# A change to a kernel

A Trainium2 kernel in raw Bass. Each change is traced through the code before it is run; then its result is given, and at the end why.

## The inputs

From the reference program:

~~~python
kernel_name = 'mk_prb_d2_jaxref_r8_fa9b73'
~~~

The reference program's inputs, by name, type and shape:

~~~text
L0_attn_x: float32 [4, 1024, 128]
L0_attn_Wqkv: float32 [128, 384]
L0_attn_bqkv: float32 [384]
L0_attn_Wout: float32 [128, 128]
L0_attn_bout: float32 [128]
L0_ffn_wqkv: float32 [24, 128]
L0_ffn_w1: float32 [8, 704, 128]
L0_ffn_w2: float32 [8, 128, 352]
L1_attn_W_in: float32 [128, 512]
L1_attn_conv_k: float32 [4, 128, 256]
L1_attn_conv_b: float32 [256]
L1_attn_W_x: float32 [256, 96]
L1_attn_W_dt: float32 [64, 256]
L1_attn_b_dt: float32 [256]
L1_attn_A_log: float32 [256, 16]
L1_attn_D: float32 [256]
L1_attn_W_out: float32 [256, 128]
L1_ffn_w_gate: float32 [352, 128]
L1_ffn_w_up: float32 [352, 128]
L1_ffn_w_down: float32 [128, 352]
~~~

## The kernel

This version passes the check below. Parts that the changes do not touch are left out, as marked.

~~~python
from contextlib import ExitStack
import numpy as np
import concourse.bass as bass
from concourse import mybir
F32 = mybir.dt.float32
BF16 = mybir.dt.bfloat16
I32 = mybir.dt.int32
U32 = mybir.dt.uint32
ALU = mybir.AluOpType
ACT = mybir.ActivationFunctionType
AX = mybir.AxisListType
P = 128
B, N = 4, 1024
TILES = N // P
HALF = N // 2
HEADS, DH = 16, 8
BAND = 64
NPAD = N + 2 * BAND
SETS = 4
HPS = HEADS // SETS
EXPERTS, F = 8, 352
CH = [(0, 128), (128, 128), (256, 96)]
DI, NST, DTR, TAPS = 256, 16, 64, 4
BLK = 16
# ... lines 25 to 29 left out
def program(nc, x, Wqkv, bqkv, Wout, bout, wr, w1, w2, W_in, conv_k, conv_b, W_x, W_dt, b_dt, A_log, Dp, W_out,
# ... lines 31 to 33 left out
    with ExitStack() as ctx:
# ... lines 35 to 40 left out
        wqkv_s = sb("wqkv_s", [P, 3 * P])
        wout_s = sb("wout_s", [P, SETS, P])
        wrT = sb("wrT", [P, 3 * EXPERTS])
        win_s = sb("win_s", [P, 2 * DI])
        conv_s = sb("conv_s", [P, TAPS, DI])
        wdt_in = sb("wdt_in", [P, 2, DTR])
        wbc_in = sb("wbc_in", [P, 2, 3, 2 * NST])
        wdt_s = sb("wdt_s", [DTR, DI])
# ... lines 49 to 57 left out
        bqk = sb("bqk", [P, 2])
        bv_b = sb("bv_b", [P, P])
        bo_b = sb("bo_b", [P, P])
        cb_s = sb("cb_s", [P, 2])
        bdt_s = sb("bdt_s", [P, 2])
# ... lines 63 to 66 left out
        one_s = sb("one_s", [P, 1])
        x0 = sb("x0", [P, TILES, P])
        x1 = sb("x1", [P, TILES, P])
        xq = sb("xq", [P, TILES, P])
        xnT = sb("xnT", [P, NPAD])
        qs = [sb(f"qs{s}", [P, HPS, N], BF16) for s in range(2)]
        ks = [sb(f"ks{s}", [P, HPS, NPAD], BF16) for s in range(2)]
        vaug = sb("vaug", [P, TILES + 1, HEADS, DH + 1])
# ... lines 75 to 77 left out
        delta = sb("delta", [P, 2, N])
        du = sb("du", [P, 2, N])
        bcp = sb("bcp", [96, N], BF16)
# ... lines 81 to 108 left out
        with ExitStack() as sec:
            x_in = sb("x_in", [P, TILES, P], F32, sec)
            xn = [sb(f"xn{k}", [P, TILES, P], F32, sec) for k in range(2)]
            xnT1 = sb("xnT1", [P, N], F32, sec)
# ... lines 113 to 116 left out
            xs = [sb(f"xs{g}", [P, TAPS - 1 + N], F32, sec) for g in range(2)]
            dtr = sb("dtr", [DTR, N], F32, sec)
            bc = sb("bc", [96, N], F32, sec)
            bch = sb("bch", [96, N], BF16, sec)
            tqx = sb("tqx", [P, N], F32, sec)
            full = sb("full", [P, N], F32, sec)
# ... lines 123 to 125 left out
            pr = sb("pr", [P, TILES, EXPERTS, EXPERTS], F32, sec)
# ... lines 127 to 132 left out
            amx = sb("amx", [P, TILES * P // BLK], F32, sec)
            rix = sb("rix", [P, TILES * P // BLK], F32, sec)
# ... lines 135 to 147 left out
        def bank(i, n=1):
            return ps[:, i:i + n, :].rearrange("p a b -> p (a b)")
        S = {name: sem(name) for name in SIGNALS}
# ... lines 151 to 172 left out
        def quantise(dve, chain, src, v, t, am, ri, n, least):
            v3 = v.rearrange("p (n k) -> p n k", k=BLK)
            src3 = src.rearrange("p (n k) -> p n k", k=BLK)
            am3, ri3 = am.unsqueeze(2).broadcast_to([P, n, BLK]), ri.unsqueeze(2).broadcast_to([P, n, BLK])
            chain(dve.tensor_reduce(am, src3, AX.X, ALU.max, apply_absolute_value=True))
            chain(dve.tensor_scalar(am, am, 1.0 / 6.0, least, ALU.mult, ALU.max))
            chain(dve.reciprocal(ri, am))
            chain(dve.tensor_tensor(v3, src3, ri3, ALU.mult))
            chain(dve.tensor_scalar(t.bitcast(I32), v.bitcast(I32), 0x7F800000, None, ALU.bitwise_and))
            chain(dve.tensor_scalar(t, t, 1.0, 1.5 * 2.0 ** 22, ALU.max, ALU.mult))
            chain(dve.scalar_tensor_tensor(out=v, in0=v, scalar=1.0 - 2.0 ** -24, in1=t, op0=ALU.mult, op1=ALU.add))
            chain(dve.tensor_tensor(v, v, t, ALU.subtract))
            chain(dve.tensor_tensor(v3, v3, am3, ALU.mult))
        @block.sync
        def _(sp):
            ctx.enter_context(nc.allow_non_contiguous_dma(reason="biases and per-channel constants, a few KB"))
            n = 0
            for dst, src in (
                (wqkv_s[:, :], Wqkv), (win_s[:, :], W_in), (conv_s[:, :, :], conv_k.rearrange("t i o -> i t o")),
                (wdt_in[:, :, :], W_x[:, 0:DTR].rearrange("(h p) c -> p h c", p=P)),
                (wdt_s[:, :], W_dt), (wo2_s[:, :, :], W_out.rearrange("(h p) c -> p h c", p=P)),
                (bqk[:, :], bqkv[0:2 * P].rearrange("(a p) -> p a", p=P)),
                (bv_b[:, :], bqkv[2 * P:3 * P].unsqueeze(0).broadcast_to([P, P])),
                (bo_b[:, :], bout.unsqueeze(0).broadcast_to([P, P])),
                (cb_s[:, :], conv_b.rearrange("(a p) -> p a", p=P)), (bdt_s[:, :], b_dt.rearrange("(a p) -> p a", p=P)),
# ... lines 198 to 204 left out
            ) + tuple((wbc_in[:, :, r, :], W_x[:, DTR:].rearrange("(h p) c -> p h c", p=P)) for r in range(3)):
# ... lines 206 to 208 left out
            for h in range(HPS):
                sp.dma_start(wout_s[32 * h:32 * h + DH, :, :], Wout.rearrange("(s h c) n -> h c s n", h=HPS, c=DH)[h]).then_inc(S["w_in"], 16)
# ... lines 211 to 223 left out
            for s in range(2):
                k3 = ks[s]
                sp.dma_start(qs[s][R_VALID:R_VALID + 1, :, :], ones_row[0:1, 0:HPS * N].rearrange("o (h t) -> o h t", h=HPS)).then_inc(S["rowdma"], 16)
# ... lines 227 to 230 left out
            def stack(a, s):
                for j in range(3):
                    src = parts_d[a, j, s * HPS * DH:(s + 1) * HPS * DH, :].rearrange("(h c) t -> c h t", c=DH)
                    for r in range(3):
                        row = (j * 3 + r if a == 0 else r * 3 + j) * DH
                        dst = qs[s % 2][row:row + DH, :, :] if a == 0 else ks[s % 2][row:row + DH, :, BAND:BAND + N]
# ... lines 237 to 289 left out
        def _(pool):
# ... lines 291 to 303 left out
            c(pool.affine_select(out=mask_q[:, :], in_=mask_q[:, :], compare_op=ALU.is_ge, fill=NEG, base=2 * BAND,
# ... lines 305 to 312 left out
            c(pool.memset(one_s[:, :], 1.0))
# ... lines 314 to 319 left out
            c(pool.memset(xnT[:, :], 0.0))
            c(pool.memset(vaug[:, :, :, DH:DH + 1], 1.0))
# ... lines 322 to 328 left out
            pool.memset(r3[:, :, 0:BAND], NEG)
            pool.memset(r3[:, :, BAND + N:NPAD], NEG).then_inc(S["rowset"], 1)
            for name, k in CREDIT.items():
                pool.sem_inc(S[name], k)
            def C(b0, b1):
# ... lines 334 to 336 left out
                if b0 is not None:
                    for a in range(2):
                        pool.wait_ge(S["hi_r"], b0 * 2 + a + 1)
                        pool.tensor_tensor(rest[:, :], full[:, :], part[:, 0, :], ALU.subtract).then_inc(S["rest1_r"], 1)
                        pool.wait_ge(S["mid_r"], b0 * 2 + a + 1)
                        pool.tensor_tensor(part[:, 2, :], rest[:, :], part[:, 1, :], ALU.subtract).then_inc(S["lo_r"], 1)
                    pool.wait_ge(S["lo_r"], b0 * 2 + 2)
            def M(b0, b1):
                if b1 is None:
                    return
                with pool.Fori(0, 2) as tb:
                    w = b1 * 2 + tb
                    def product(n_, g):
# ... lines 350 to 353 left out
                        pool.tensor_tensor(dBu[g][n_ % 2][:, :], du[:, g, bass.ds(tb * HALF, HALF)], bs[n_ % 2][:, :], ALU.mult)\
                            .then_inc(S["dBu_r"], 1)
                    def pair(e, g):
# ... lines 357 to 359 left out
                        pool.tensor_tensor(hcs[g][:, :], hc[g][0][:, :], hc[g][1][:, :], ALU.add).then_inc(S["hcs_r"], 1)
# ... lines 361 to 376 left out
        def _(act):
            act.wait_ge(S["w_in"], 16 * N_W)
            act.activation(A_s[:, :, :], al_s[:, :, :], ACT.Exp).then_inc(S["a_neg"], 1)
            for e in range(EXPERTS):
                for k in range(3):
                    act.wait_ge(S["st_tr"], 9 * e + 3 * k + 3)
                    o = bank(3 * (e % 2) + k)
                    if k < 2:
                        act.copy(w1T[:, e, k * F:(k + 1) * F], o[:, 0:F]).then_inc(S["st_cp"], 1)
                    else:
                        act.copy(w2T[:, e, 0:2, :], o[:, 0:2 * P].rearrange("p (c h) -> p c h", c=2))
                        act.copy(w2T[0:96, e, 2, :], o[0:96, 2 * P:3 * P]).then_inc(S["st_cp"], 1)
            act.wait_ge(S["wg_t"], 7)
            act.copy(wguT[:, :], ps[:, 6:8, 0:F]).then_inc(S["wg_c"], 1)
# ... lines 391 to 393 left out
            act.copy(wrT[:, :], bank(1)[:, 0:24]).then_inc(S["wg_c"], 1)
            def C(b0, b1):
                if b1 is not None:
                    act.wait_ge(S["ln1"], b1 + 1)
                    act.activation(std[1][:, :], mv[1][:, :, 1], ACT.Sqrt, bias=eps_s[:, :]).then_inc(S["std1_r"], 1)
                if b0 is not None:
                    act.wait_ge(S["ln0"], b0 + 1)
                    act.activation(std[0][:, :], mv[0][:, :, 1], ACT.Sqrt, bias=eps_s[:, :]).then_inc(S["std0_r"], 1)
                if b1 is not None:
                    for h in range(2):
                        act.wait_ge(S["xnT1_p"], b1 * 2 + h + 1)
                        act.copy(xnT1[:, h * HALF:(h + 1) * HALF], bank(h)).then_inc(S["xnT1_r"], 1)
# ... lines 406 to 442 stand in the diff
                        if b0 is None:
                            return
                        v = (b0 * 2 + tb) * 24 + k
                        m = CH[k % 3][1]
                        act.wait_ge(S["a_p"], v + 1)
                        act.wait_ge(S["h_r"], nth("h_r", v - 2))
                        act.activation(sa[k % 2][0:m, :], bank(k % 2)[0:m, :], ACT.Tanh, scale=0.5).then_inc(S["sa_r"], 1)
                    def b_copy(n_):
                        if b1 is None:
                            return
# ... lines 453 to 455 left out
                        act.copy(bs[n_ % 2][:, :], bank(4)).then_inc(S["bb_r"], 1)
                    def decay(n_, g):
# ... lines 458 to 462 left out
                        act.activation(dA[g][n_ % 2][:, :], delta[:, g, bass.ds(tb * HALF, HALF)], ACT.Exp,
                                       scale=A_s[:, g, n_:n_ + 1]).then_inc(S["dA_r"], 1)
# ... lines 465 to 479 left out
            def T(b0, b1):
                def minus_max(s):
                    v = b0 * SETS + s
                    act.wait_ge(S["nmT_p"], nth("nmT_p", v))
                    act.wait_ge(S["mp_out"], v * 16 + 1)
                    act.copy(nmT[:, :], bank(5).bitcast(BF16)[0:3 * HPS, :]).then_inc(S["nmT_r"], 1)
                def probs(s, i, par):
                    w = (b0 * SETS + s) * TILES + i
                    act.wait_ge(S["s2_p"], w + 1)
                    act.wait_ge(S["pv_p"], nth("pv_p", w - 2))
                    act.activation(pt[par][:, :, :, :], bank(2 * par, 2), ACT.Exp, scale=float(DH) ** -0.5).then_inc(S["p_r"], 1)
                def first_pass(s):
                    if b1 is None:
                        return
                    for i in range(TILES):
                        j, f = i % 2, b1 * TILES + i
                        if s == 0:
                            act.wait_ge(S["xqT_p"], nth("xqT_p", f))
                            act.wait_ge(S["gu_p"], nth("gu_p", f - 2))
                            act.copy(xqT[j][:, :], bank(5)[:, j * P:(j + 1) * P]).then_inc(S["xqT_r"], 1)
                            act.wait_ge(S["gu_p"], nth("gu_p", f))
                            act.wait_ge(S["hb_r"], nth("hb_r", f - 2))
                            act.activation(tg[j][:, :], bank(6)[:, 0:F], ACT.Tanh, scale=0.5).then_inc(S["tg_r"], 1)
                        else:
                            act.wait_ge(S["hqT_p"], nth("hqT_p", f))
                            act.wait_ge(S["dn_p"], nth("dn_p", f - 2))
                            act.copy(hqT[j][:, 0:2, :], bank(5 - j)[:, 0:2 * P].rearrange("p (c t) -> p c t", c=2))
                            act.copy(hqT[j][0:96, 2, :], bank(5 - j)[0:96, 2 * P:3 * P]).then_inc(S["hqT_r"], 1)
                def gather(s, half):
                    act.wait_ge(S["pv_p"], nth("pv_p", (b0 * SETS + s) * TILES + 4 * half + 3))
                    act.copy(att[:, s, half * HALF:(half + 1) * HALF], bank(4 + half)).then_inc(S["o_c"], 1)
# ... lines 511 to 527 left out
        def _(pe):
# ... lines 529 to 538 left out
            pe.wait_ge(S["q_w"], 18)
            for k in range(2):
                for c, (f0, m) in enumerate(CH):
                    pe.transpose(bank(6 + k)[:, f0:f0 + m], stg_s[0:m, 3 * k + c, :], ident[0:m, 0:m]).then_inc(S["wg_t"], 1)
            pe.wait_ge(S["st_cp"], 3 * EXPERTS)
            pe.transpose(bank(1)[:, 0:24], wr_s[:, :], ident[0:24, 0:24]).then_inc(S["wg_t"], 1)
            for c, (f0, m) in enumerate(CH):
                pe.transpose(bank(0)[0:m, c * P:(c + 1) * P], std_s[:, f0:f0 + m], ident[:, :]).then_inc(S["wg_t"], 1)
            pe.wait_ge(S["wg_c"], 3)
            def turn(k, name):
                for h in range(2):
                    for i in range(4):
# ... lines 551 to 616 stand in the diff
                        if b0 is None:
                            return
                        v = (b0 * 2 + tb) * 24 + k
                        f0, m = CH[k % 3]
                        if gate:
                            pe.wait_ge(S["h_r"], nth("h_r", v - 1))
                        else:
                            pe.wait_ge(S["h1_r"], nth("h1_r", v - 2))
                        pe.matmul(bank(2 if gate else k % 2)[0:m, :], w1T[:, k // 3, gate * F + f0:gate * F + f0 + m],
                                  xnT[:, bass.ds(tb * HALF + BAND, HALF)], start=True, stop=True).then_inc(S["g_p" if gate else "a_p"], 1)
                    def down(e, s):
# ... lines 628 to 630 left out
                        if s == 0:
                            pe.wait_ge(S["h_r"], nth("h_r", 3 * v + 2))
                            pe.wait_ge(S["o_r"], nth("o_r", v - 1))
# ... lines 634 to 636 left out
                        if s == 3:
                            t.then_inc(S["o_p"], 1)
                    def spread(n_, which):
# ... lines 640 to 646 left out
                        pe.matmul(bank(4 + which), sel[:, which * NST + n_:which * NST + n_ + 1].broadcast_to([96, P]),
                                  bcp[:, bass.ds(tb * HALF, HALF)], start=True, stop=True).then_inc(S["cc_p" if which else "bb_p"], 1)
# ... lines 649 to 654 left out
                    if b1 is not None:
                        pe.wait_ge(S["yg_r"], nth("yg_r", (b1 * 2 + tb) * 2 - 1))
# ... lines 657 to 687 left out
            def T(b0, b1):
                def scores_q(s, i):
# ... lines 690 to 694 left out
                    pe.wait_ge(S["max_r"], nth("max_r", w - 2))
# ... lines 696 to 703 left out
                    t.then_inc(S["s1_p"], 1)
                def gate_turn(i):
                    f = b1 * TILES + i
                    pe.wait_ge(S["xqT_r"], nth("xqT_r", f - 2))
                    pe.transpose(bank(5)[:, (i % 2) * P:(i % 2 + 1) * P], xq[:, i, :], ident[:, :]).then_inc(S["xqT_p"], 1)
                def gate_up(i):
                    f = b1 * TILES + i
                    pe.wait_ge(S["xqT_r"], nth("xqT_r", f))
                    pe.wait_ge(S["hb_r"], nth("hb_r", f - 1))
                    for k in range(2):
                        t = pe.matmul(bank(6 + k)[:, 0:F], xqT[i % 2][:, :], wguT[:, k * F:(k + 1) * F], start=True, stop=True)
                    t.then_inc(S["gu_p"], 1)
                def down_turn(i):
                    f = b1 * TILES + i
                    pe.wait_ge(S["hqT_r"], nth("hqT_r", f - 2))
                    for c, (f0, m) in enumerate(CH):
                        t = pe.transpose(bank(5 - i % 2)[0:m, c * P:(c + 1) * P], hb[:, i, f0:f0 + m], ident[:, :])
                    t.then_inc(S["hqT_p"], 1)
                def down(i):
                    f = b1 * TILES + i
                    pe.wait_ge(S["hqT_r"], nth("hqT_r", f))
# ... lines 725 to 730 left out
                    t.then_inc(S["dn_p"], 1)
                def first_pass(s):
                    if s >= 2 and b0 is not None:
                        pe.wait_ge(S["stack_in"], b0 * 16 * 72 + 16 * 18 * (s + 1))
                        pe.wait_ge(S["p_r"], nth("p_r", (b0 * SETS + 1) * TILES + TILES - 1))
                        pe.wait_ge(S["o_c"], nth("o_c", (b0 * SETS + 1) * 2 + 1))
# ... lines 737 to 751 left out
                def turn_max(s):
# ... lines 753 to 755 left out
                    if b1 is not None and s in (0, 2):
                        name = "xqT_r" if s == 0 else "hqT_r"
                        pe.wait_ge(S[name], nth(name, b1 * TILES + TILES - 1))
                    pe.wait_ge(S["nmT_r"], nth("nmT_r", v - 1))
                    pe.wait_ge(S["nm_lo"], v + 1)
# ... lines 761 to 763 left out
                    t.then_inc(S["nmT_p"], 1)
                def second_pass(s):
# ... lines 766 to 768 left out
                    def scores_k(i):
                        pe.wait_ge(S["p_r"], nth("p_r", base + i - 2))
# ... lines 771 to 776 left out
                        t.then_inc(S["s2_p"], 1)
                    def values(i):
                        o = bank(4 + i // 4)
                        if i % 4 == 0:
                            pe.wait_ge(S["o_c"], nth("o_c", (b0 * SETS + s) * 2 + i // 4 - 2))
                            pe.matmul(o, identb[:, :], zerob[:, :], start=True, stop=True, skip_group_check=True)
                        pe.wait_ge(S["p_r"], nth("p_r", base + i))
                        for j in range(2):
                            for h in range(HPS):
                                t = pe.matmul(o[32 * h:32 * h + DH + 1, (i % 4) * P:(i % 4 + 1) * P], vaug[:, i + j, s * HPS + h, :],
# ... lines 787 to 789 left out
                    pe.wait_ge(S["max_r"], nth("max_r", (b0 * SETS + s // 2 * 2 + 1) * TILES + TILES - 1))
                    if b1 is not None and s == 2:
                        pe.wait_ge(S["hqT_r"], nth("hqT_r", b1 * TILES + TILES - 1))
# ... lines 793 to 805 left out
                if b0 is not None:
                    pe.wait_ge(S["att_r"], nth("att_r", (b0 + 1) * 2 * SETS - 1))
                    for h in range(2):
# ... lines 809 to 812 left out
                        t.then_inc(S["wo_p"], 1)
            sections(pe, M, T, C)
        @block.vector
        def _(dve):
            qn = 0
            def wchain(ins):
                nonlocal qn
                qn += 1
                ins.then_inc(S["q_w"], 1)
                dve.wait_ge(S["q_w"], qn)
            for c in (2, 5):
                dve.memset(stg_s[96:P, c, :], 0.0).then_inc(S["stz"], 1)
            dve.wait_ge(S["stz"], 2)
            dve.wait_ge(S["w_in"], 16 * N_W)
            gu = stg_s[:, :, :].rearrange("p c d -> p (c d)")
            quantise(dve, wchain, gu, gu, tw[:, :], am_w[:, :], ri_w[:, :], 48, 1e-12)
            quantise(dve, wchain, std_s[:, :], std_s[:, :], tw[:, 0:F], am_w[:, 0:F // BLK], ri_w[:, 0:F // BLK], F // BLK, 1e-12)
            assert qn == 18
            dve.wait_ge(S["a_neg"], 1)
            dve.tensor_scalar(A_s[:, :, :], A_s[:, :, :], -1.0, None, ALU.mult).then_inc(S["a_neg"], 1)
# ... lines 833 to 840 left out
            def C(b0, b1):
                link0, n0 = chain("link0", None if b0 is None else b0 * N_LINK0)
                link1, n1 = chain("link1", None if b1 is None else b1 * N_LINK1)
                def spread_of(k, src, name, at):
                    for i in range(TILES):
                        t = dve.bn_stats(stats[:, i, :], src[:, i, :])
                    (link1 if k else link0)(t)
# ... lines 848 to 852 left out
                def normalise(k, src, at):
                    dve.wait_ge(S[f"std{k}_r"], at + 1)
                    (link1 if k else link0)(dve.reciprocal(rstd[k][:, :], std[k][:, :]))
                    for i in range(TILES):
                        t = dve.tensor_scalar(xn[k][:, i, :], src[:, i, :], mv[k][:, i, 0:1], rstd[k][:, i:i + 1], ALU.subtract, ALU.mult)
                    t.then_inc(S[f"xn{k}_r"], 1)
                def split(a):
                    dve.wait_ge(S["full_r"], b0 * 2 + a + 1)
                    dve.tensor_copy(part[:, 0, :], full[:, :]).then_inc(S["hi_r"], 1)
                    dve.wait_ge(S["rest1_r"], b0 * 2 + a + 1)
                    dve.tensor_copy(part[:, 1, :], rest[:, :]).then_inc(S["mid_r"], 1)
# ... lines 864 to 867 left out
                    spread_of(0, x_in, "ln0", b0)
                if b1 is not None:
                    normalise(1, x0, b1)
                    for g in range(2):
                        t = dve.memset(xs[g][:, 0:TAPS - 1], 0.0)
                    t.then_inc(S["xs_pad"], 1)
                if b0 is not None:
                    normalise(0, x_in, b0)
                    if b1 is not None:
                        dve.wait_ge(S["x1_r"], b1 + 1)
# ... lines 878 to 912 stand in the diff
                    sh = [P, TILES, EXPERTS, EXPERTS]
                    rq = rt[:, :, 0:8].unsqueeze(3).broadcast_to(sh)
                    rk = rt[:, :, 8:16].unsqueeze(2).broadcast_to(sh)
                    rv = rt[:, :, 16:24].unsqueeze(2).broadcast_to(sh)
                    mx, num, dn = r64
# ... lines 918 to 924 stand in the diff
                    link0(dve.tensor_reduce(dn[:, :, :], pr[:, :, :, :], AX.X, ALU.add))
                    link0(dve.tensor_tensor(pr[:, :, :, :], pr[:, :, :, :], rv, ALU.mult))
                    link0(dve.tensor_reduce(num[:, :, :], pr[:, :, :, :], AX.X, ALU.add))
                    link0(dve.reciprocal(dn[:, :, :], dn[:, :, :]))
                    link0(dve.tensor_tensor(num[:, :, :], num[:, :, :], dn[:, :, :], ALU.mult))
                    settle(dve)
                    for i in range(TILES):
                        t = dve.max(top[:, i, :], num[:, i, :])
                    link0(t)
                    settle(dve)
                    for i in range(TILES):
                        t = dve.max_index(topi[:, i, :], top[:, i, :], num[:, i, :])
# ... lines 937 to 942 stand in the diff
                    link0(dve.tensor_tensor(pw[2][:, :], pw[0][:, :], pw[1][:, :], ALU.mult))
                    s3 = [P, TILES, EXPERTS]
                    io = iota8[:, :].unsqueeze(1).broadcast_to(s3)
                    link0(dve.tensor_tensor(score[:, :, :], io, topf[:, :, 0:1].broadcast_to(s3), ALU.is_equal))
                    link0(dve.tensor_tensor(eqs[:, :, :], io, topf[:, :, 1:2].broadcast_to(s3), ALU.is_equal))
# ... lines 948 to 960 stand in the diff
                if b1 is not None:
                    dve.memset(carry[:, :, :], 0.0).then_inc(S["carry_r"], 1)
                settle(dve)
                with dve.Fori(0, 2) as tb:
                    def hidden(k):
                        if b0 is None:
                            return
                        v = (b0 * 2 + tb) * 24 + k
                        m = CH[k % 3][1]
                        dve.wait_ge(S["sa_r"], v + 1)
                        dve.scalar_tensor_tensor(out=sa[k % 2][0:m, :], in0=sa[k % 2][0:m, :], scalar=1.0, in1=bank(k % 2)[0:m, :],
                                                 op0=ALU.add, op1=ALU.mult).then_inc(S["h1_r"], 1)
                    def times_g(k):
# ... lines 974 to 977 left out
                        dve.wait_ge(S["h1_r"], nth("h1_r", v))
                        dve.wait_ge(S["g_p"], v + 1)
                        if k % 3 == 0 and e >= 2:
                            dve.wait_ge(S["o_p"], (b0 * 2 + tb) * EXPERTS + e - 1)
                        dve.tensor_tensor(hT[e % 2][0:m, k % 3, :], sa[k % 2][0:m, :], bank(2)[0:m, :], ALU.mult).then_inc(S["h_r"], 1)
                    def gather(e):
# ... lines 984 to 986 left out
                        dve.wait_ge(S["o_p"], v + 1)
                        dve.wait_ge(S["o_r"], nth("o_r", v - 1))
                        for s in range(4):
                            xa = x0[:, bass.ds(tb * 4 + s, 1), :].rearrange("p o d -> p (o d)")
                            t = dve.scalar_tensor_tensor(out=xa, in0=bank(3)[:, s * P:(s + 1) * P],
                                                         scalar=score[:, bass.ds(tb * 4 + s, 1), e], in1=xa, op0=ALU.mult, op1=ALU.add)
                        t.then_inc(S["o_r"], 1)
                    def scan(n_, g):
# ... lines 995 to 998 left out
                        dve.wait_ge(S["dA_r"], 2 * t + g + 1)
                        dve.wait_ge(S["dBu_r"], nth("dBu_r", 2 * t + g))
                        dve.tensor_tensor_scan(hs[g][:, :], dA[g][n_ % 2][:, :], dBu[g][n_ % 2][:, :], carry[:, g, n_:n_ + 1],
                                               ALU.mult, ALU.add).then_inc(S["h_s"], 1)
                    def times_c(n_, g):
# ... lines 1004 to 1010 left out
                        dve.tensor_tensor(hc[g][n_ % 2][:, :], hs[g][:, :], bank(5), ALU.mult).then_inc(S["hc_r"], 1)
                        dve.tensor_copy(carry[:, g, n_:n_ + 1], hs[g][:, HALF - 1:HALF]).then_inc(S["carry_r"], 1)
                    if b1 is not None:
                        dve.wait_ge(S["carry_r"], b1 * (4 * NST + 1) + tb * (2 * NST) + 1)
# ... lines 1015 to 1033 left out
                    if b1 is not None:
                        w = b1 * 2 + tb
                        dve.wait_ge(S["y_p"], nth("y_p", 2 * (w * EXPERTS + EXPERTS - 1) + 1))
                        for g in range(2):
                            uh = u[:, g, bass.ds(tb * HALF, HALF)]
                            dve.scalar_tensor_tensor(out=uh, in0=uh, scalar=D_s[:, g:g + 1], in1=bank(6 + g), op0=ALU.mult, op1=ALU.add)\
                                .then_inc(S["yy_r"], 1)
                            dve.wait_ge(S["yy_r"], w * 2 + g + 1)
                            dve.tensor_tensor(uh, uh, sres[:, g, bass.ds(tb * HALF, HALF)], ALU.mult).then_inc(S["yg_r"], 1)
                if b0 is not None:
                    dve.wait_ge(S["o_r"], nth("o_r", b0 * 2 * EXPERTS + 2 * EXPERTS - 1))
                if b1 is not None:
                    dve.wait_ge(S["yg_r"], nth("yg_r", b1 * 4 + 3))
            def T(b0, b1):
                def maxima(s, i, j):
# ... lines 1049 to 1051 left out
                    dve.wait_ge(S["s1_p"], w + 1)
                    o = negmax[:, i, :] if isinstance(i, int) else negmax[:, bass.ds(i, 1), :].rearrange("p o h -> p (o h)")
                    dve.tensor_reduce(o, bank(2 * j, 2).rearrange("p (h k) -> p h k", h=HPS), AX.X, ALU.max,
                                      negate=True).then_inc(S["max_r"], 1)
                def first_pass(s):
# ... lines 1057 to 1063 left out
                    for i in range(TILES):
                        f = b1 * TILES + i
                        maxima(s, i, i % 2)
                        if s == 0:
                            dve.wait_ge(S["tg_r"], f + 1)
                            dve.scalar_tensor_tensor(out=tgg[:, :], in0=tg[i % 2][:, :], scalar=1.0, in1=bank(6)[:, 0:F],
                                                     op0=ALU.add, op1=ALU.mult).then_inc(S["tgg_r"], 1)
                            dve.wait_ge(S["tgg_r"], f + 1)
                            dve.tensor_tensor(hb[:, i, :], tgg[:, :], bank(7)[:, 0:F], ALU.mult).then_inc(S["hb_r"], 1)
                        else:
                            dve.wait_ge(S["dn_p"], nth("dn_p", f))
                            dve.tensor_tensor(res[:, i, :], x1[:, i, :], bank(6 + i % 2)[:, 0:P], ALU.add).then_inc(S["res_r"], 1)
                def split_max(s):
# ... lines 1077 to 1079 left out
                    dve.wait_ge(S["max_r"], nth("max_r", v * TILES + TILES - 1))
                    dve.wait_ge(S["nmT_p"], nth("nmT_p", v - 1))
                    dve.tensor_copy(nmp[:, :, 0, :], negmax[:, :, :]).then_inc(S["nm_hi"], 1)
                    dve.wait_ge(S["nm_hi"], v + 1)
                    dve.tensor_tensor(nmr[:, :, :], negmax[:, :, :], nmp[:, :, 0, :], ALU.subtract).then_inc(S["nm_rest"], 1)
# ... lines 1085 to 1087 left out
                    dve.tensor_tensor(nmp[:, :, 2, :], nmr[:, :, :], nmp[:, :, 1, :], ALU.subtract).then_inc(S["nm_lo"], 1)
                def second_pass(s):
                    if b0 is None and (b1 is None or s > 1):
                        return
                    for half in range(2):
                        if b1 is not None and s < 2:
                            i = 4 * s + 2 * half
                            link, _ = chain("q_h", (b1 * 4 + i // 2) * 9)
                            dve.wait_ge(S["hb_r"], nth("hb_r", b1 * TILES + i + 1))
                            hf = hb[:, i:i + 2, :].rearrange("p o d -> p (o d)")
                            quantise(dve, link, hf, hf, tq[:, :], amax[:, :], rinv[:, :], 2 * F // BLK, 2e-12)
                        if b0 is not None:
                            v = (b0 * SETS + s) * 2 + half
                            o = att[:, s, half * HALF:(half + 1) * HALF]
                            link, _ = chain("den_r", v * 3)
                            dve.wait_ge(S["o_c"], nth("o_c", v))
                            dve.wait_ge(S["att_r"], nth("att_r", v - 1))
                            link(dve.transpose(turned[:, :], o))
                            link(dve.reciprocal(rden[:, :], turned[:, :].rearrange("p (b c) -> p b c", c=32)[:, :, DH]))
                            link(dve.transpose(turned[:, :].rearrange("p (b c) -> p b c", c=32),
                                               rden[:, :].unsqueeze(2).broadcast_to([P, HALF // 32, 32])))
                            dve.tensor_tensor(o, o, turned[:, :], ALU.mult).then_inc(S["att_r"], 1)
# ... lines 1110 to 1116 left out
                if b0 is not None:
                    for h in range(2):
                        dve.wait_ge(S["wo_p"], b0 * 2 + h + 1)
                        xa = x0[:, 4 * h:4 * h + 4, :]
                        dve.tensor_tensor(xa, xa, bank(h).rearrange("p (i d) -> p i d", i=4), ALU.add).then_inc(S["x0_r"], 1)
                    dve.wait_ge(S["x0_r"], b0 * 2 + 2)
            sections(dve, M, T, C)
N_W = 26
N_CST = 20
N_LINK0 = 20
N_LINK1 = 17
CREDIT = {"pv_p": 2, "p_r": 2, "max_r": 2, "att_r": 2, "o_c": 2, "nmT_p": 1, "nmT_r": 1, "mp_out": 1, "xqT_r": 2, "gu_p": 2, "hb_r": 2,
          "hqT_r": 2, "dn_p": 2, "res_r": 2, "h1_r": 2, "h_r": 2, "o_r": 1, "bb_r": 1, "hc_r": 2, "hcs_r": 2, "y_p": 2,
          "yg_r": 2, "dBu_r": 4, "h_s": 4}
SIGNALS = (
    "std0_r", "std1_r", "xn0_r", "xn1_r", "link0", "link1", "q_h", "den_r", "g_p", "a_p", "cc_p", "bb_p",
# ... lines 1133 to 1142 stand in the diff
        'L1_attn_W_in', 'L1_attn_conv_k', 'L1_attn_conv_b', 'L1_attn_W_x', 'L1_attn_W_dt', 'L1_attn_b_dt', 'L1_attn_A_log',
        'L1_attn_D', 'L1_attn_W_out', 'L1_ffn_w_gate', 'L1_ffn_w_up', 'L1_ffn_w_down']
def kernel(**inputs):
    import concourse.bacc as bacc
    from concourse.bass_utils import run_bass_kernel_spmd
    nc = bacc.Bacc("TRN2", target_bir_lowering=False, num_devices=1)
    arrays, args = {}, []
    for name in _INS:
        a = np.ascontiguousarray(inputs[name])
        arrays[f"in_{name}"] = a
        args.append(nc.dram_tensor(f"in_{name}", a.shape, mybir.dt.from_np(a.dtype), kind="ExternalInput").ap())
    args.append(nc.dram_tensor("out_0", (B, N, P), F32, kind="ExternalOutput").ap())
# ... lines 1155 to 1157 left out
~~~

## The check

Each version is built for the chip and then run in the instruction-level simulator with its race detector on. The run must end, and the outputs must be finite and agree with the reference within bounds. A version can fail by a data race, a semaphore race, a deadlock, NaN or inf, wrong values, a read of memory that it has not written, or a refusal by the build. The simulator fills memory that was never written with NaN and refuses most reads of bytes that still belong to an earlier tile.

## Change 1, to the kernel above

~~~diff
--- before.py
+++ after.py
@@ -406,37 +406,43 @@
                     for g in range(2):
                         act.wait_ge(S["in_p"], b1 * 4 + g + 1)
                         act.copy(xs[g][:, TAPS - 1:TAPS - 1 + N], bank(2 + 2 * g, 2)).then_inc(S["in_r"], 1)
+                if b0 is not None:
+                    for h in range(2):
+                        act.wait_ge(S["xnT_p"], b0 * 2 + h + 1)
+                        act.copy(xnT[:, BAND + h * HALF:BAND + (h + 1) * HALF], bank(h)).then_inc(S["xnT_r"], 1)
+                if b1 is not None:
                     for g in range(2):
                         act.wait_ge(S["in_p"], b1 * 4 + 3 + g)
                         act.activation(sres[:, g, :], bank(6 if g == 0 else 2, 2), ACT.Silu).then_inc(S["in_r"], 1)
-                if b0 is not None:
-                    for h in range(2):
-                        act.wait_ge(S["xnT_p"], b0 * 2 + h + 1)
-                        act.copy(xnT[:, BAND + h * HALF:BAND + (h + 1) * HALF], bank(h)).then_inc(S["xnT_r"], 1)
-                if b1 is not None:
-                    for g in range(2):
+                for g in range(2):
+                    if b1 is not None:
                         act.wait_ge(S["conv_p"], b1 * 2 + g + 1)
                         act.activation(u[:, g, :], bank(4 + 2 * g, 2), ACT.Silu, bias=cb_s[:, g:g + 1]).then_inc(S["u_r"], 1)
-                if b0 is not None:
-                    act.wait_ge(S["qk_p"], b0 * 2 + 1)
-                    act.activation(full[:, :], bank(2, 2), ACT.Identity, bias=bqk[:, 0:1]).then_inc(S["full_r"], 1)
+                    if b0 is not None and g == 0:
+                        act.wait_ge(S["qk_p"], b0 * 2 + 1)
+                        act.activation(full[:, :], bank(2, 2), ACT.Identity, bias=bqk[:, 0:1]).then_inc(S["full_r"], 1)
                 if b1 is not None:
                     act.wait_ge(S["dbc_p"], b1 * 2 + 1)
                     act.copy(dtr[:, :], bank(4, 2)[0:DTR, :]).then_inc(S["dbc_r"], 1)
-                    act.wait_ge(S["dbc_p"], b1 * 2 + 2)
-                    act.copy(bc[:, :], bank(6, 2)[0:96, :]).then_inc(S["dbc_r"], 1)
-                    act.wait_ge(S["z_r"], b1 * 2 + 2)
-                    act.activation(delta[:, :, :], delta[:, :, :], ACT.Exp).then_inc(S["sp_r"], 1)
-                    act.wait_ge(S["sp_r"], b1 * 2 + 1)
-                    act.activation(delta[:, :, :], delta[:, :, :], ACT.Ln, bias=one_s[:, :]).then_inc(S["sp_r"], 1)
-                if b0 is not None:
+                if b0 is not None:
+                    act.wait_ge(S["rexp_i"], b0 + 1)
+                    act.activation(pr[:, :, :, :], pr[:, :, :, :], ACT.Exp).then_inc(S["rexp_o"], 1)
                     act.wait_ge(S["qk_p"], b0 * 2 + 2)
                     act.wait_ge(S["part_out"], b0 * 32 + 16)
                     act.activation(full[:, :], bank(0, 2), ACT.Identity, bias=bqk[:, 1:2]).then_inc(S["full_r"], 1)
-                    act.wait_ge(S["rexp_i"], b0 + 1)
-                    act.activation(pr[:, :, :, :], pr[:, :, :, :], ACT.Exp).then_inc(S["rexp_o"], 1)
+                if b1 is not None:
+                    for g in range(2):
+                        act.wait_ge(S["z_r"], b1 * 2 + g + 1)
+                        act.activation(delta[:, g, :], delta[:, g, :], ACT.Exp).then_inc(S["sp_r"], 1)
+                    act.wait_ge(S["dbc_p"], b1 * 2 + 2)
+                    act.copy(bc[:, :], bank(4, 2)[0:96, :]).then_inc(S["dbc_r"], 1)
+                if b0 is not None:
                     act.wait_ge(S["two_i"], b0 + 1)
                     act.activation(pw[0][:, :], pw[0][:, :], ACT.Exp).then_inc(S["two_o"], 1)
+                if b1 is not None:
+                    for g in range(2):
+                        act.wait_ge(S["sp_r"], b1 * 4 + g + 1)
+                        act.activation(delta[:, g, :], delta[:, g, :], ACT.Ln, bias=one_s[:, :]).then_inc(S["sp_r"], 1)
             def M(b0, b1):
                 with act.Fori(0, 2) as tb:
                     def half_silu(k):
@@ -551,66 +557,78 @@
                         t = pe.transpose(bank(h)[:, i * P:(i + 1) * P], xn[k][:, 4 * h + i, :], ident[:, :])
                     t.then_inc(S[name], 1)
             def C(b0, b1):
+                def in_proj(g):
+                    if g == 3:
+                        pe.wait_ge(S["in_r"], b1 * 4 + 1)
+                    for h in range(2):
+                        t = pe.matmul(bank((2, 4, 6, 2)[g] + h), win_s[:, g * P:(g + 1) * P], xnT1[:, h * HALF:(h + 1) * HALF],
+                                      start=True, stop=True)
+                    t.then_inc(S["in_p"], 1)
+                def conv(g):
+                    pe.wait_ge(S["in_r"], b1 * 4 + 2 + g)
+                    for h in range(2):
+                        for k in range(TAPS):
+                            t = pe.matmul(bank(4 + 2 * g + h), conv_s[:, k, g * P:(g + 1) * P],
+                                          xs[g][:, k + h * HALF:k + h * HALF + HALF], start=(k == 0), stop=(k == TAPS - 1))
+                    t.then_inc(S["conv_p"], 1)
+                def to_heads(a):
+                    for h in range(2):
+                        t = pe.matmul(bank(2 - 2 * a + h), wqkv_s[:, a * P:(a + 1) * P], xnT[:, BAND + h * HALF:BAND + (h + 1) * HALF],
+                                      start=True, stop=True)
+                    t.then_inc(S["qk_p"], 1)
                 if b1 is not None:
                     pe.wait_ge(S["xn1_r"], b1 + 1)
                     turn(1, "xnT1_p")
                     pe.wait_ge(S["xnT1_r"], b1 * 2 + 2)
-                    for g in range(4):
-                        if g == 3:
-                            pe.wait_ge(S["in_r"], b1 * 4 + 1)
-                        for h in range(2):
-                            t = pe.matmul(bank((2, 4, 6, 2)[g] + h), win_s[:, g * P:(g + 1) * P], xnT1[:, h * HALF:(h + 1) * HALF],
-                                          start=True, stop=True)
-                        t.then_inc(S["in_p"], 1)
+                    for g in range(3):
+                        in_proj(g)
                 if b0 is not None:
                     pe.wait_ge(S["xn0_r"], b0 + 1)
                     turn(0, "xnT_p")
                 if b1 is not None:
+                    in_proj(3)
                     pe.wait_ge(S["xs_pad"], b1 + 1)
-                    for g in range(2):
-                        pe.wait_ge(S["in_r"], b1 * 4 + 2 + g)
-                        for h in range(2):
-                            for k in range(TAPS):
-                                t = pe.matmul(bank(4 + 2 * g + h), conv_s[:, k, g * P:(g + 1) * P],
-                                              xs[g][:, k + h * HALF:k + h * HALF + HALF], start=(k == 0), stop=(k == TAPS - 1))
-                        t.then_inc(S["conv_p"], 1)
-                    pe.wait_ge(S["in_r"], b1 * 4 + 4)
+                    conv(0)
                 if b0 is not None:
                     pe.wait_ge(S["xnT_r"], b0 * 2 + 2)
-                    for a in range(2):
-                        for h in range(2):
-                            t = pe.matmul(bank(2 - 2 * a + h), wqkv_s[:, a * P:(a + 1) * P], xnT[:, BAND + h * HALF:BAND + (h + 1) * HALF],
-                                          start=True, stop=True)
-                        t.then_inc(S["qk_p"], 1)
+                    if b1 is not None:
+                        pe.wait_ge(S["in_r"], b1 * 4 + 4)
+                    to_heads(0)
+                if b1 is not None:
+                    conv(1)
+                if b0 is not None:
+                    for i in range(TILES):
+                        t = pe.matmul(bank(0)[:, i * 24:(i + 1) * 24], xnT[:, BAND + i * P:BAND + (i + 1) * P], wrT[:, :], start=True, stop=True)
+                    t.then_inc(S["rt_p"], 1)
+                    pe.matmul(bank(1)[:, 0:P], xnT[:, N:N + P], wqkv_s[:, 2 * P:3 * P], start=True, stop=True).then_inc(S["v_p"], 1)
                 if b1 is not None:
                     pe.wait_ge(S["u_r"], b1 * 2 + 2)
                     for h in range(2):
                         for g in range(2):
                             t = pe.matmul(bank(4 + h)[0:DTR, :], wdt_in[:, g, :], u[:, g, h * HALF:(h + 1) * HALF], start=(g == 0), stop=(g == 1))
                     t.then_inc(S["dbc_p"], 1)
+                if b0 is not None:
+                    pe.wait_ge(S["rt_r"], b0 + 1)
+                    pe.wait_ge(S["v_r"], b0 * 3 + 1)
+                    to_heads(1)
+                    pe.wait_ge(S["full_r"], b0 * 2 + 1)
+                if b1 is not None:
+                    pe.wait_ge(S["dbc_r"], b1 * 2 + 1)
+                    for g in range(2):
+                        for h in range(2):
+                            t = pe.matmul(bank((6, 2)[g] + h), wdt_s[:, g * P:(g + 1) * P], dtr[:, h * HALF:(h + 1) * HALF], start=True, stop=True)
+                        t.then_inc(S["dt_p"], 1)
                     for h in range(2):
                         for g in range(2):
-                            t = pe.matmul(bank(6 + h)[0:96, :], wbc_in[:, g, :, :].rearrange("p r c -> p (r c)"), u[:, g, h * HALF:(h + 1) * HALF],
+                            t = pe.matmul(bank(4 + h)[0:96, :], wbc_in[:, g, :, :].rearrange("p r c -> p (r c)"), u[:, g, h * HALF:(h + 1) * HALF],
                                           start=(g == 0), stop=(g == 1))
                     t.then_inc(S["dbc_p"], 1)
-                if b0 is not None:
-                    pe.wait_ge(S["full_r"], b0 * 2 + 1)
+                    pe.wait_ge(S["z_r"], b1 * 2 + 1)
+                if b0 is not None:
                     for j in range(TILES):
-                        t = pe.matmul(bank(2 + j // 4)[:, (j % 4) * P:(j % 4 + 1) * P], xnT[:, j * P:(j + 1) * P], wqkv_s[:, 2 * P:3 * P],
+                        t = pe.matmul(bank(6 + j // 4)[:, (j % 4) * P:(j % 4 + 1) * P], xnT[:, j * P:(j + 1) * P], wqkv_s[:, 2 * P:3 * P],
                                       start=True, stop=True)
                     t.then_inc(S["v_p"], 1)
-                if b1 is not None:
-                    pe.wait_ge(S["dbc_r"], b1 * 2 + 2)
-                    for g in range(2):
-                        for h in range(2):
-                            t = pe.matmul(bank(4 + 2 * g + h), wdt_s[:, g * P:(g + 1) * P], dtr[:, h * HALF:(h + 1) * HALF], start=True, stop=True)
-                        t.then_inc(S["dt_p"], 1)
-                if b0 is not None:
-                    pe.wait_ge(S["full_r"], b0 * 2 + 2)
-                    for i in range(TILES):
-                        t = pe.matmul(bank(0)[:, i * 24:(i + 1) * 24], xnT[:, BAND + i * P:BAND + (i + 1) * P], wrT[:, :], start=True, stop=True)
-                    t.then_inc(S["rt_p"], 1)
-                    pe.matmul(bank(1)[:, 0:P], xnT[:, N:N + P], wqkv_s[:, 2 * P:3 * P], start=True, stop=True).then_inc(S["v_p"], 1)
             def M(b0, b1):
                 with pe.Fori(0, 2) as tb:
                     def up(k, gate):
@@ -878,35 +896,13 @@
                         dve.wait_ge(S["xn1_r"], b1 + 1)
                     dve.tensor_tensor(x0[:, :, :], x_in[:, :, :], bo_b[:, :].unsqueeze(1).broadcast_to([P, TILES, P]), ALU.add)\
                         .then_inc(S["x0_in"], 1)
+                if b1 is not None:
+                    nb = TILES * P // BLK
+                    quantise(dve, link1, xn[1][:, :, :].rearrange("p i d -> p (i d)"), xq[:, :, :].rearrange("p i d -> p (i d)"),
+                             tqx[:, :], amx[:, :], rix[:, :], nb, 1e-12)
+                bv3 = bv_b[:, :].rearrange("p (h c) -> p h c", h=HEADS).unsqueeze(1)
+                if b0 is not None:
                     split(0)
-                if b1 is not None:
-                    bcr = tqx[0:96, :]
-                    dve.wait_ge(S["dbc_r"], b1 * 2 + 2)
-                    link1(dve.tensor_copy(bch[:, :], bc[:, :]))
-                    link1(dve.tensor_copy(bcp[0:32, :], bch[0:32, :]))
-                    link1(dve.tensor_tensor(bcr, bc[:, :], bch[:, :], ALU.subtract))
-                    link1(dve.tensor_copy(bch[:, :], bcr))
-                    link1(dve.tensor_copy(bcp[32:64, :], bch[32:64, :]))
-                    link1(dve.tensor_tensor(bcp[64:96, :], tqx[64:96, :], bch[64:96, :], ALU.subtract))
-                bv3 = bv_b[:, :].rearrange("p (h c) -> p h c", h=HEADS).unsqueeze(1)
-                if b0 is not None:
-                    dve.wait_ge(S["v_p"], b0 * 2 + 1)
-                    for k in range(2):
-                        dve.tensor_tensor(vaug[:, 4 * k:4 * k + 4, :, 0:DH], bank(2 + k).rearrange("p (j h c) -> p j h c", j=4, h=HEADS),
-                                          bv3.broadcast_to([P, 4, HEADS, DH]), ALU.add).then_inc(S["v_r"], 1)
-                if b1 is not None:
-                    for g in range(2):
-                        dve.wait_ge(S["dt_p"], b1 * 2 + g + 1)
-                        dve.tensor_scalar(delta[:, g, :], bank(4 + 2 * g, 2), bdt_s[:, g:g + 1], 20.0, ALU.add, ALU.min).then_inc(S["z_r"], 1)
-                if b0 is not None:
-                    split(1)
-                if b1 is not None:
-                    dve.wait_ge(S["sp_r"], b1 * 2 + 2)
-                    dve.tensor_scalar(delta[:, :, :], delta[:, :, :], 0.001, 0.1, ALU.max, ALU.min).then_inc(S["dl_r"], 1)
-                    dve.wait_ge(S["dl_r"], b1 + 1)
-                    for g in range(2):
-                        dve.tensor_tensor(du[:, g, :], delta[:, g, :], u[:, g, :], ALU.mult).then_inc(S["du_r"], 1)
-                if b0 is not None:
                     dve.wait_ge(S["rt_p"], b0 + 1)
                     dve.tensor_copy(rt[:, :, :], bank(0)[:, 0:TILES * 24].rearrange("p (i c) -> p i c", i=TILES)).then_inc(S["rt_r"], 1)
                     dve.wait_ge(S["rt_r"], b0 + 1)
@@ -918,7 +914,7 @@
                     link0(dve.tensor_tensor(pr[:, :, :, :], rq, rk, ALU.mult))
                     link0(dve.tensor_reduce(mx[:, :, :], pr[:, :, :, :], AX.X, ALU.max))
                     dve.tensor_tensor(pr[:, :, :, :], pr[:, :, :, :], mx[:, :, :].unsqueeze(3).broadcast_to(sh), ALU.subtract).then_inc(S["rexp_i"], 1)
-                    dve.wait_ge(S["v_p"], b0 * 2 + 2)
+                    dve.wait_ge(S["v_p"], b0 * 2 + 1)
                     dve.tensor_tensor(vaug[:, TILES:TILES + 1, :, 0:DH], bank(1)[:, 0:P].rearrange("p (j h c) -> p j h c", j=1, h=HEADS),
                                       bv3, ALU.add).then_inc(S["v_r"], 1)
                     dve.wait_ge(S["rexp_o"], b0 + 1)
@@ -937,6 +933,12 @@
                     link0(t)
                     link0(dve.tensor_copy(topf[:, :, :], topi[:, :, :]))
                     dve.tensor_tensor(pw[0][:, :], top[:, :, 1], top[:, :, 0], ALU.subtract).then_inc(S["two_i"], 1)
+                if b1 is not None:
+                    for g in range(2):
+                        dve.wait_ge(S["dt_p"], b1 * 2 + g + 1)
+                        dve.tensor_scalar(delta[:, g, :], bank((6, 2)[g], 2), bdt_s[:, g:g + 1], 20.0, ALU.add, ALU.min).then_inc(S["z_r"], 1)
+                if b0 is not None:
+                    split(1)
                     dve.wait_ge(S["two_o"], b0 + 1)
                     link0(dve.tensor_scalar(pw[1][:, :], pw[0][:, :], 1.0, 2.0, ALU.add, ALU.mult))
                     link0(dve.reciprocal(pw[1][:, :], pw[1][:, :]))
@@ -948,13 +950,31 @@
                     link0(dve.tensor_tensor(score[:, :, :], score[:, :, :], pw[1][:, :].unsqueeze(2).broadcast_to(s3), ALU.mult))
                     link0(dve.tensor_tensor(eqs[:, :, :], eqs[:, :, :], pw[2][:, :].unsqueeze(2).broadcast_to(s3), ALU.mult))
                     link0(dve.tensor_tensor(score[:, :, :], score[:, :, :], eqs[:, :, :], ALU.add))
+                if b1 is not None:
+                    bcr = tqx[0:96, :]
+                    dve.wait_ge(S["dbc_r"], b1 * 2 + 2)
+                    link1(dve.tensor_copy(bch[:, :], bc[:, :]))
+                    link1(dve.tensor_copy(bcp[0:32, :], bch[0:32, :]))
+                    link1(dve.tensor_tensor(bcr, bc[:, :], bch[:, :], ALU.subtract))
+                    link1(dve.tensor_copy(bch[:, :], bcr))
+                    link1(dve.tensor_copy(bcp[32:64, :], bch[32:64, :]))
+                    link1(dve.tensor_tensor(bcp[64:96, :], tqx[64:96, :], bch[64:96, :], ALU.subtract))
+                if b0 is not None:
+                    dve.wait_ge(S["v_p"], b0 * 2 + 2)
+                    for k in range(2):
+                        dve.tensor_tensor(vaug[:, 4 * k:4 * k + 4, :, 0:DH], bank(6 + k).rearrange("p (j h c) -> p j h c", j=4, h=HEADS),
+                                          bv3.broadcast_to([P, 4, HEADS, DH]), ALU.add).then_inc(S["v_r"], 1)
+                if b1 is not None:
+                    for g in range(2):
+                        dve.wait_ge(S["sp_r"], b1 * 4 + 3 + g)
+                        dve.tensor_scalar(delta[:, g, :], delta[:, g, :], 0.001, 0.1, ALU.max, ALU.min).then_inc(S["dl_r"], 1)
+                        dve.wait_ge(S["dl_r"], b1 * 2 + g + 1)
+                        dve.tensor_tensor(du[:, g, :], delta[:, g, :], u[:, g, :], ALU.mult).then_inc(S["du_r"], 1)
+                if b0 is not None:
                     dve.wait_ge(S["x0_in"], b0 + 1)
                     dve.wait_ge(S["v_r"], b0 * 3 + 3)
                     assert n0[0] == N_LINK0, n0
                 if b1 is not None:
-                    nb = TILES * P // BLK
-                    quantise(dve, link1, xn[1][:, :, :].rearrange("p i d -> p (i d)"), xq[:, :, :].rearrange("p i d -> p (i d)"),
-                             tqx[:, :], amx[:, :], rix[:, :], nb, 1e-12)
                     dve.wait_ge(S["du_r"], b1 * 2 + 2)
                     assert n1[0] == N_LINK1, n1
             def M(b0, b1):
@@ -1133,10 +1153,10 @@
     "settled", "section", "w_in", "cst", "st_tr", "rowset", "pad", "rowdma", "stack_in", "x_in", "hi_r", "mid_r",
     "lo_r", "part_out", "nmT_r", "mp_out", "mp_in", "pv_p", "res_r", "o_out", "x1_r", "rest1_r", "bb_r", "h_s",
     "dBu_r", "hc_r", "y_p", "hcs_r", "a_neg", "st_cp", "wg_t", "wg_c", "ln1", "ln0", "xnT1_p", "xnT1_r", "in_p",
-    "in_r", "xnT_p", "xnT_r", "conv_p", "u_r", "qk_p", "full_r", "dbc_p", "dbc_r", "z_r", "sp_r", "rexp_i",
-    "rexp_o", "two_i", "two_o", "h_r", "sa_r", "dA_r", "nmT_p", "s2_p", "p_r", "xqT_p", "gu_p", "xqT_r", "hb_r",
-    "tg_r", "hqT_p", "dn_p", "hqT_r", "o_c", "q_w", "xs_pad", "v_p", "dt_p", "rt_p", "h1_r", "o_r", "o_p", "yg_r",
-    "max_r", "s1_p", "nm_lo", "att_r", "wo_p", "stz", "x0_in", "v_r", "dl_r", "du_r", "rt_r", "carry_r", "yy_r",
+    "in_r", "xnT_p", "xnT_r", "conv_p", "u_r", "qk_p", "full_r", "dbc_p", "dbc_r", "rexp_i", "rexp_o", "z_r",
+    "sp_r", "two_i", "two_o", "h_r", "sa_r", "dA_r", "nmT_p", "s2_p", "p_r", "xqT_p", "gu_p", "xqT_r", "hb_r",
+    "tg_r", "hqT_p", "dn_p", "hqT_r", "o_c", "q_w", "xs_pad", "rt_p", "v_p", "rt_r", "v_r", "dt_p", "h1_r", "o_r",
+    "o_p", "yg_r", "max_r", "s1_p", "nm_lo", "att_r", "wo_p", "stz", "x0_in", "dl_r", "du_r", "carry_r", "yy_r",
     "tgg_r", "nm_hi", "nm_rest", "nm_mid", "x0_r",
 )
 _INS = ['L0_attn_x', 'L0_attn_Wqkv', 'L0_attn_bqkv', 'L0_attn_Wout', 'L0_attn_bout', 'L0_ffn_wqkv', 'L0_ffn_w1', 'L0_ffn_w2',
~~~

### Trace

1. The diff in order.
- ACT `C`: the `xnT` copies move ahead of `sres`. `full` a=0 sits between the two `u` activations, and `rexp` precedes `full` a=1. Exp and Ln on `delta` run per `g`, so `sp_r` counts 4 per batch. `bc` reads banks 4-5.
- PE `C`: helpers `in_proj`, `conv`, `to_heads`. The router and the padding value tile move ahead of `to_heads(1)`. `dt` goes to banks 6-7 and 2-3, B/C to 4-5, values to 6-7.
- DVE `C`: `quantise` comes early. Router and padding value follow `split(0)`, then `z_r`, `split(1)`, B/C split, values and the delta clamp. `v_p` thresholds swap and `dl_r` counts 2 per batch.
- `SIGNALS`: reordered names.

2. Banks 0-1 with both batches present. `turn(1)` fills them, and `pe.wait_ge(S["xnT1_r"], b1 * 2 + 2)` stands before `turn(0)`. The router matmuls (bank 0) and padding value (bank 1) come after `xnT_r >= b0*2+2`, so ACT has copied both halves. Does `to_heads(1)`, writing `bank(0+h)`, overwrite unread data? It follows `rt_r >= b0+1` (DVE copied bank 0) and `v_r >= b0*3+1`. DVE's first `v_r` of the batch is now the bank-1 read, because the `TILES:TILES+1` add precedes the loop over `k`. ACT's `full` a=1 then reads after `qk_p >= b0*2+2`. Both old contents are consumed first.

3. Banks 2-3. `in_proj(0)` writes and `xs[0]` reads (`in_r` +1). `in_proj(3)` waits exactly that. `sres[1]` reads and makes `in_r` b1*4+4, which PE awaits before `to_heads(0)`. `full` a=0 reads (`full_r` b0*2+1), which PE awaits before `dt` g=1 writes bank 2. With `b0` None, the last section, the explicit `in_r >= b1*4+4` wait is absent. Can `dt` g=1 meet the `sres[1]` read? PE has waited `u_r >= b1*2+2`, incremented by ACT instructions behind `sres[1]` in its stream. The Trainium skill's PSUM page states that the ScalarE queue is strict FIFO, and these increments are attached to engine instructions. The PE `dbc_r` wait comes later still. The read is finished.

4. Banks 4-5 and 6-7. `conv(0)` into 4-5 waits `in_r` b1*4+2, the `xs[1]` read. `conv(1)` into 6-7 waits b1*4+3, the `sres[0]` read. `dbc` one overwrites 4-5 after `u_r` b1*2+2. B/C overwrites 4-5 after `dbc_r` b1*2+1, the `dtr` copy, and ACT now reads `bank(4, 2)[0:96, :]`, matching. `dt` g=0 goes to 6-7 after `u[1]` was read, and DVE reads `bank((6, 2)[g], 2)`, matching. Values go to `6 + j // 4` after `z_r >= b1*2+1`, the DVE read of 6-7. DVE reads `bank(6 + k)` after `v_p >= b0*2+2`. With `b1` None, banks 6-7 have no earlier user in this section. At startup the `wguT` read is behind `wg_c >= 3`.

5. Counts, b=0 and b=3. `sp_r`: Exp 0 and 1 give 1, 2; Ln waits 1, 2 and gives 3, 4; DVE waits 3, 4. For b1=3, 13 and 14 are awaited by Ln, 15 and 16 by DVE. `dl_r`: waits 1, 2; for b=3, 7, 8. `v_p`: padding is 1, values 2; for b=3, 7, 8, as DVE waits. `v_r`: 1 padding plus 2, and the closing wait of b0*3+3 holds. `dbc_r` remains 2 per batch. Each is incremented by one engine in queue order, so no foreign increment can meet a threshold. Link counts are unchanged: the nine `quantise` links and six B/C links only swap places.

6. Does the new interleaving close a cycle? ACT blocks at `rexp_i` after `dtr`. DVE reaches `rexp_i` needing `full_r` 1, Pool's `rest1_r`, and `rt_p`. PE gives `rt_p` after `to_heads(0)` and `conv(1)`, which need `in_r` and `xnT_r`. `dtr` needs `dbc_p` 1, behind `u_r` 2, with no DVE need past `xs_pad` and `xn0_r`. DVE then waits `v_p` 1 (already issued ahead of `dbc`) and `rexp_o`. PE's `to_heads(1)` needs `rt_r` and `v_r` 1, both before DVE's `rexp_o` wait. `dt` then needs `full_r` 1 and `dbc_r` 1, both earlier on ACT.

DVE reaches `z_r` after `two_i`, and its `dt_p` is available. ACT's `full` a=1 precedes its `z_r` wait and needs `qk_p` 2 and `part_out` b0*32+16. The latter follows `split(0)` and Pool's `lo_r`, both long before. DVE `split(1)` thus gets `full_r` 2. `two_o` needs ACT past Exp (`z_r` given) and `bc`, whose matmuls precede PE's `z_r` wait. The values and Ln follow. Every wait points backward.

The single-batch sections drop nodes from this order and leave no missing producer.

7. SBUF reuse. `quantise` writes `xq` and `tqx` from `xn[1]`, which PE only reads. `bcr` in `tqx` comes later on the same `link1` chain, each link waited. `full` is overwritten only after `part_out`, hence after DVE's and Pool's reads; `part` likewise. `delta[:, g, :]` passes DVE, ACT twice and DVE, each hand-over waited; `du` waits its own `dl_r`. `vaug` padding and body are disjoint writes. No new operand uses GpSimd on PSUM, and the dtypes stay unchanged.

8. The section end loses PE's `full_r` b0*2+2 wait. Could M's PE matmul into bank 0 meet ACT's `full` a=1? DVE's `split(1)` waits that count before finishing C, as it waits `sp_r`, `two_o`, `dbc_r` and `v_p`. The body of `sections` is left out, so its barrier is not visible. The `dbc`, `z_r` and `du_r` endings are all seen by DVE. The renamed order of `SIGNALS` retains each moved name once.

9. Weighing: no fault follows from the printed lines. The riskiest new access is `dt` g=1 into banks 2-3 when `b0` is None; it closes with `pe.wait_ge(S["u_r"], b1 * 2 + 2)` behind `sres[1]` on ACT. Next is values into 6-7, closed by `pe.wait_ge(S["z_r"], b1 * 2 + 1)`. The remaining doubt is in unprinted consumers of `sp_r`, `dl_r` or `v_p`. A pass is expected.

Verdict before the run: it passes the check (chance of passing: 88 in 100).

### Result

The version failed with a data race.

~~~text
RaceCondition: Single-core race (core 0)
READ(xn1) without proper synchronization with prior op WRITE(xn1) which is DVE instruction #2210, but this READ is only synchronized with DVE instructions through #2205.
Prior Instruction I-10581 : DVE TensorScalarPtr out=[dt.float32@xn1_set+512:[[1024, 128], [1, 128]]] in=[dt.float32@x0_set+512:[[1024, 128], [1, 128]], dt.float32@mv1_set+8:[[16, 128], [1, 1]], dt.float32@rstd1_set+4:[[8, 128], [1, 1]]] op0=AluOpType.subtract reverse0=False op1=AluOpType.mult reverse1=False apply_transpose=False is_tensor_scalar_addr=False is_scalar_tensor_tensor=False is_tensor_tensor_scan=False negate_second_output=False 
Current Instruction I-10587 : DVE TensorReduce out=[dt.float32@amx_set:[[64, 128], [1, 64]]] in=[dt.float32@xn1_set:[[1024, 128], [16, 64], [1, 16]]] op=AluOpType.max axis=AxisListType.X apply_absolute_value=True  update:S[link1]++1
~~~

## Trying a fix

The READ is I-10587, the first `tensor_reduce` of `quantise(dve, link1, xn[1]...)`. The WRITE is I-10581, DVE #2210, the `i = 4` `tensor_scalar` of `normalise(1, x0, b1)`. #2205 is its `reciprocal`, the last op that `link1` waits for; the eight `tensor_scalar` follow as #2206 to #2213 and only the last increments `xn1_r`. I-10584 ends them, two `xs` memsets follow, then the READ. So this is the section with `b0` None: `dve.wait_ge(S["xn1_r"], b1 + 1)` stands only under `if b0 is not None`. Formerly `quantise` came after the `dbc_r`, `dt_p` and `sp_r` waits, which PE's `xn1_r` wait precedes. The move lost that path. DVE must await `xn1_r` itself in the `b1` branch before `quantise`, which covers both kinds of section. No other printed move shows this slip.

~~~diff
--- before.py
+++ after.py
@@ -899,4 +899,5 @@
                 if b1 is not None:
                     nb = TILES * P // BLK
+                    dve.wait_ge(S["xn1_r"], b1 + 1)
                     quantise(dve, link1, xn[1][:, :, :].rearrange("p i d -> p (i d)"), xq[:, :, :].rearrange("p i d -> p (i d)"),
                              tqx[:, :], amx[:, :], rix[:, :], nb, 1e-12)
~~~

`xn1_r` rises once per batch, on the last `tensor_scalar`, so `b1 + 1` covers all eight writes and `quantise` then reads settled data. The increment stands earlier in DVE's own stream, so the wait cannot deadlock, and where `b0` is present it repeats a wait already met. No count or space changes. What remains is a second fault in the moved bank or `delta` accesses of later sections; the printed waits cover those, so a pass is likely. Chance of passing: 88 in 100.

The patched version passed the check.

The pass confirms that an `xn1_r` wait ahead of the early `quantise` orders its reads; the patched version was not run on a chip. The patch cures the fault and keeps the whole change. DVE only waits for its own eight writes, and with `b0` present the second wait is already met. Moving the nested `xn1_r` wait out of `if b0 is not None:`, ahead of the `x0` add, would serve as well.

## Why change 1 failed

The deciding rule, that a same-engine read-after-write on DVE needs proper synchronization, is in the message, and the Trainium skill's VectorE page names a semaphore for it. In the older kernel the order reached DVE indirectly, through PE and ACT, even with `b0` None. The added wait is a real cure, not a mask. Chip harm is unclear: that page measured stale same-engine reads, but also that one intervening DVE op removed them, and two `xs` memsets intervene here. This kernel was not run on a chip.

The trace in hindsight. Step 7 fell short at "`quantise` writes `xq` and `tqx` from `xn[1]`, which PE only reads." The sentence holds, but the step looked for other readers and never named the writer, DVE's own `normalise`.

Step 5 counted the moved links and found them merely to "swap places", without listing the waits that the move left behind. Step 6 says that single-batch sections "drop nodes from this order and leave no missing producer"; that is sound for deadlock, but a dropped node also takes its waits. Reading the nested `if b1 is not None:` under `if b0 is not None:` with `b0` None would have shown that DVE meets no wait that brings `xn1_r`, directly or through another engine, before the early `quantise`. Step 3 ran that very case for PSUM banks only. Step 9 was therefore false in "no fault follows from the printed lines", and it ranked the wrong access as riskiest. The patched version adds the one wait that this reading asks for.

To carry over. When a block moves earlier on its engine, list the waits it formerly stood behind, including indirect ones through other engines, and find what still orders each operand's writer, on the same engine too, and every engine's reads of what the block overwrites, under every `None` case of the surrounding conditions.
